# Two-layer graph attention network with residual connections and layer normalisation

A Trainium2 kernel in raw Bass, and a series of changes to it. Each change is traced through the code, then its result is given.

A setup phase transposes `x` by chunks on the tensor engine, projects it, and prepares per-node weights whose float16 high and low halves lie in `wts_pos` and `wts_neg`. Layer 0 then walks the row tiles: the scalar engine turns `adj` into fp8 `present` bytes, the vector engine combines them with the sign of the score in `branch`, and `pack` squeezes each edge into a two-bit digit that `unpack` later spreads into fp8 masks for `multiply`. `fold_tile` joins the halves, divides, adds the residual and takes the statistics, while gpsimd computes the inverse deviation. Layer 1 reads the packed words back from DRAM and repeats the masked product with one weight set, built by groups through the two halves of `scratch`. Explicit semaphores order the engines: most buffers have a count for being filled and a count for being read, with two slots for most tiles and one completion semaphore per slot of a repeated DMA.

## The inputs

The reference program's inputs, by name, type and shape:

~~~text
x: float32 [8192, 128]
adj: int32 [8192, 8192]
L0_gnn_W: float32 [128, 128]
L0_gnn_b_W: float32 [128]
L0_gnn_a_vec: float32 [256]
L0_gnn_b_a: float32 [1]
L1_gnn_W_fc: float32 [128, 128]
L1_gnn_b_fc: float32 [128]
L1_gnn_w_att: float32 [256]
L1_gnn_b_att: float32 []
~~~

## The kernel

This version passes the check below.

~~~python
def build_two_layer_gat(nc, x, adj, w0t, b0, a12, ba, w1, b1, watt, packer, eye, out):
    import concourse.bass as bass
    from concourse import mybir
    from contextlib import ExitStack
    dt = mybir.dt
    F32, F16, F8, U8, U16, I32 = dt.float32, dt.float16, dt.float8e4, dt.uint8, dt.uint16, dt.int32
    ALU, ACT, AX = mybir.AluOpType, mybir.ActivationFunctionType, mybir.AxisListType
    MAX = bass.bass_isa.ReduceOp.max
    ds = bass.ds
    P = 128
    N, D = x.shape
    TILES = N // P
    QUARTERS = 4
    CH = N // QUARTERS
    JQ = CH // P
    JH = TILES // 2
    DIGITS = 4
    GROUP = P // DIGITS
    WORDS = GROUP // 2
    HALF = D + 1
    COLS = 2 * HALF
    XC = 512
    XT = XC // P
    CHUNKS = N // XC
    GJ = 8
    NG = TILES // GJ
    SLOPE = 0.2
    EPS = 1e-5
    LO = 2.0 ** 11
    TOP = 2.0 ** 25
    MASK = 0x4040
    NEG_BYTE = 47
    STEPS0 = 8
    adj_v = adj.rearrange("(t p) (q c) -> t p q c", p=P, q=QUARTERS)
    x_chunks = x.rearrange("(c k p) d -> c p k d", k=XT, p=P)
    x_tiles = x.rearrange("(t p) d -> t p d", p=P)
    out_tiles = out.rearrange("(t p) d -> t p d", p=P)
    words_dram = nc.dram_tensor("words_dram", (TILES, P, TILES * WORDS), U16, kind="Internal").ap()
    xh_dram = nc.dram_tensor("xh_dram", (TILES, P, 2 * D), F32, kind="Internal").ap()
    def row(dram, t):
        return dram[ds(t, 1)].rearrange("o p d -> p (o d)")
    ctx = ExitStack()
    with ctx:
        def sb(name, shape, dtype):
            return ctx.enter_context(nc.sbuf_tensor(name, shape, dtype))
        def pb(name, shape, dtype):
            return ctx.enter_context(nc.psum_tensor(name, shape, dtype))
        def sem(name):
            return ctx.enter_context(nc.semaphore(name))
        s2_row = sb("s2_row", [P, N], F32)
        wts_pos = sb("wts_pos", [P, TILES, COLS], F16)
        wts_neg = sb("wts_neg", [P, TILES, COLS], F16)
        adj_in = sb("adj_in", [P, QUARTERS, CH], I32)
        h1_all = adj_in[:, :, :].rearrange("p q c -> p (q c)").bitcast(F32).rearrange("p (t d) -> p t d", d=D)
        present = sb("present", [P, QUARTERS, CH], U8)
        words_in = present[:, :, :].rearrange("p q c -> p (q c)").bitcast(U16).rearrange(
            "p (s w) -> p s w", w=TILES * WORDS)
        branch = sb("branch", [P, QUARTERS, CH], U8)
        words = sb("words", [P, 2, TILES, WORDS], U16)
        masks = sb("masks", [P, 2, 2, TILES, P], U8)
        h_all = masks[:, :, :, :, :].rearrange("p a b t i -> p (a b t i)").bitcast(F32).rearrange(
            "p (t d) -> p t d", d=D)
        scratch = sb("scratch", [P, 2, GJ * D], F32)
        xT_sb = scratch[:, :, 0:XC]
        hT_sb = scratch[:, :, XC:2 * XC]
        acc = sb("acc", [P, 2, 2 * COLS], F32)
        x_in = acc[:, :, :].rearrange("p a c -> p (a c)")[:, 0:2 * XC].rearrange(
            "p (b k d) -> p b k d", b=2, k=XT)
        x_res = sb("x_res", [P, 2, D], F32)
        xh = sb("xh", [P, 2, 2 * D], F32)
        total = sb("total", [P, COLS], F32)
        num = sb("num", [P, HALF], F32)
        guarded = sb("guarded", [P, HALF], F32)
        pre = sb("pre", [P, 2, D], F32)
        x1T_sb = sb("x1T_sb", [P, P], F32)
        w0t_sb = sb("w0t_sb", [P, D], F32)
        w1_sb = sb("w1_sb", [P, D], F32)
        eye_sb = sb("eye_sb", [P, P], F32)
        a2_rep = sb("a2_rep", [P, P], F32)
        ones = a2_rep
        diag = x1T_sb
        b1_row = sb("b1_row", [P, D], F32)
        wdst_row = sb("wdst_row", [P, D], F32)
        mean_row = sb("mean_row", [P, HALF], F32)
        hsum = sb("hsum", [P, D], F32)
        packer_sb = sb("packer_sb", [P, WORDS], dt.bfloat16)
        a12_sb = sb("a12_sb", [P, 2], F32)
        b0_sb = sb("b0_sb", [P, 1], F32)
        ba_sb = sb("ba_sb", [P, 1], F32)
        s12 = sb("s12", [P, TILES, 2], F32)
        s_dst = sb("s_dst", [P, TILES], F32)
        thr = sb("thr", [P, TILES], F32)
        zM = sb("zM", [P, TILES], F32)
        zlow = sb("zlow", [P, TILES], F32)
        alpha = sb("alpha", [P, TILES], F32)
        beta = sb("beta", [P, TILES], F32)
        v = sb("v", [P, 2, TILES], F32)
        vK = sb("vK", [P, 2, TILES], F32)
        vD = sb("vD", [P, 2, TILES], F32)
        chunk_stats = sb("chunk_stats", [P, 3, CHUNKS], F32)
        hmax_t = sb("hmax_t", [P, TILES], F32)
        cst = sb("cst", [P, 10], F32)
        sig_bias = sb("sig_bias", [P, 1], F32)
        eps = sb("eps", [P, 1], F32)
        minus_half = sb("minus_half", [P, 1], F32)
        iszero = sb("iszero", [P, 1], F32)
        rden = sb("rden", [P, 2], F32)
        bn = sb("bn", [P, 6], F32)
        mv = sb("mv", [P, 2, 2], F32)
        veps = sb("veps", [P, 1], F32)
        rstd = sb("rstd", [P, 2], F32)
        bank = [pb(f"bank{i}", [P, 512], F32) for i in range(8)]
        acc_ps = [(bank[0], bank[1]), (bank[2], bank[3])]
        pack_ps = [bank[4], bank[5]]
        x1T_ps, h1_ps = bank[6], bank[7]
        xT_ps, hT_ps, s2_ps, hn_ps, s12_ps = bank[0:2], bank[2:4], bank[4], bank[5], bank[6]
        const_in = sem("const_in")
        dve_const = sem("dve_const")
        x_in_landed = [sem("x_in_landed0"), sem("x_in_landed1")]
        xT_done, xT_copied = sem("xT_done"), sem("xT_copied")
        hT_done, hT_copied = sem("hT_done"), sem("hT_copied")
        hT_maxed = sem("hT_maxed")
        s2_done, s2_copied = sem("s2_done"), sem("s2_copied")
        hn_done, hn_copied = sem("hn_done"), sem("hn_copied")
        setup = sem("setup")
        hmax_in, hmax_out = sem("hmax_in"), sem("hmax_out")
        diag_ready, hsum_done = sem("diag_ready"), sem("hsum_done")
        exp_in, exp_out = sem("exp_in"), sem("exp_out")
        vk_ready = sem("vk_ready")
        y_pos, y_neg = sem("y_pos"), sem("y_neg")
        hi_pos, hi_neg = sem("hi_pos"), sem("hi_neg")
        lo_pos, lo_neg = sem("lo_pos"), sem("lo_neg")
        den_step = sem("den_step")
        adj_landed = [sem(f"adj_landed{q}") for q in range(QUARTERS)]
        present_made, branch_made, edges_made = sem("present_made"), sem("branch_made"), sem("edges_made")
        packed, words_made = sem("packed"), sem("words_made")
        words_stored = [sem("words_stored0"), sem("words_stored1")]
        masks_made, acc_done, acc_copied = sem("masks_made"), sem("acc_done"), sem("acc_copied")
        x_res_landed = [sem("x_res_landed0"), sem("x_res_landed1")]
        fold, stats_made, veps_made, rstd_made = sem("fold"), sem("stats_made"), sem("veps_made"), sem("rstd_made")
        x1_made, x1T_done, x1T_copied, h1_done = sem("x1_made"), sem("x1T_done"), sem("x1T_copied"), sem("h1_done")
        h1_biased, h1_made, hsum_added = sem("h1_biased"), sem("h1_made"), sem("hsum_added")
        xh_stored = [sem("xh_stored0"), sem("xh_stored1")]
        h1_in = [sem(f"h1_in{g}") for g in range(NG)]
        max1_in, max1_out = sem("max1_in"), sem("max1_out")
        y1, hi1, lo1 = sem("y1"), sem("hi1"), sem("lo1")
        words_landed = [sem("words_landed0"), sem("words_landed1")]
        any_made, masks1_made, acc1_done, acc1_copied = sem("any_made"), sem("masks1_made"), sem("acc1_done"), sem("acc1_copied")
        x1_landed = [sem("x1_landed0"), sem("x1_landed1")]
        fold1, stats1, veps1, rstd1, out_made = sem("fold1"), sem("stats1"), sem("veps1"), sem("rstd1"), sem("out_made")
        out_stored = [sem("out_stored0"), sem("out_stored1")]
        act_passed, dve_passed, pe_passed = sem("act_passed"), sem("dve_passed"), sem("pe_passed")
        block = ctx.enter_context(nc.Block())
        CONSTS = 11
        @block.sync
        def _(sp):
            for dst, src in (
                (eye_sb[:, :], eye), (w0t_sb[:, :], w0t), (a12_sb[:, :], a12),
                (b0_sb[:, :], b0), (ba_sb[:, :], ba.to_broadcast([P, 1])),
                (packer_sb[:, :], packer), (w1_sb[:, :], w1),
                (b1_row[:, :], b1.to_broadcast([P, D])), (wdst_row[:, :], watt[:, D:2 * D].to_broadcast([P, D])),
            ):
                sp.dma_start(dst, src).then_inc(const_in, 16)
            for b in range(2):
                sp.dma_start(x_in[:, b], x_chunks[b]).then_inc(x_in_landed[b], 16)
            with sp.Fori(1, CHUNKS // 2) as u:
                for b in range(2):
                    sp.wait_ge(xT_done, 2 * u + b - 1)
                    sp.dma_start(x_in[:, b], x_chunks[ds(2 * u + b, 1)].rearrange(
                        "o p k d -> p (o k) d")).then_inc(x_in_landed[b], 16)
            def feed(t):
                for q in range(QUARTERS):
                    sp.wait_ge(present_made, 4 * (t - 1) + q + 1)
                    sp.dma_start(adj_in[:, q, :], adj_v[ds(t, 1), :, q, :].rearrange(
                        "o p c -> p (o c)")).then_inc(adj_landed[q], 16)
            def residual(t, b, first=False):
                if not first:
                    sp.wait_ge(fold, STEPS0 * (t - 1))
                sp.dma_start(x_res[:, b, :], row(x_tiles, t)).then_inc(x_res_landed[b], 16)
            def store_words(t, b):
                sp.wait_ge(words_made, 2 * t + 2)
                sp.dma_start(row(words_dram, t), words[:, b].rearrange("p t w -> p (t w)")).then_inc(
                    words_stored[b], 16)
            def store_xh(t, b):
                sp.wait_ge(h1_made, t + 1)
                sp.dma_start(row(xh_dram, t), xh[:, b, :]).then_inc(xh_stored[b], 16)
            feed(1)
            feed(2)
            store_words(0, 0)
            for t in range(2):
                residual(t, t, first=True)
                feed(t + 3)
                store_words(t + 1, (t + 1) % 2)
            with sp.Fori(0, (TILES - 6) // 2) as u:
                for k in range(2):
                    t = 2 * u + k + 2
                    residual(t, k)
                    store_xh(t - 2, k)
                    feed(t + 3)
                    store_words(t + 1, 1 - k)
            for t in range(TILES - 4, TILES):
                residual(t, t % 2)
                store_xh(t - 2, t % 2)
                if t + 3 < TILES:
                    feed(t + 3)
                if t + 1 < TILES:
                    store_words(t + 1, (t + 1) % 2)
            sp.wait_ge(present_made, 4 * TILES)
            def load_h1(g):
                sp.dma_start(h1_all[:, GJ * g:GJ * (g + 1), :],
                             xh_dram[GJ * g:GJ * (g + 1), :, D:2 * D].rearrange("t p d -> p t d")).then_inc(
                    h1_in[g], 16)
            sp.wait_ge(xh_stored[0], 16 * (JH - 1))
            sp.wait_ge(xh_stored[1], 16 * (JH - 1))
            for g in range(NG - 1):
                load_h1(g)
            for b in range(2):
                sp.wait_ge(words_stored[b], 16 * JH)
            sp.wait_ge(edges_made, 4 * TILES)
            def load_words(t, b, first=False):
                if not first:
                    sp.wait_ge(any_made, t - 1)
                sp.dma_start(words_in[:, b, :], row(words_dram, t)).then_inc(words_landed[b], 16)
            def load_x1(t, b, first=False):
                if first:
                    sp.wait_ge(fold, STEPS0 * (TILES - 1 + b))
                else:
                    sp.wait_ge(fold1, 7 * (t - 1))
                sp.dma_start(x_res[:, b, :], xh_dram[ds(t, 1), :, 0:D].rearrange(
                    "o p d -> p (o d)")).then_inc(x1_landed[b], 16)
            def store_out(t, b):
                sp.wait_ge(out_made, t + 1)
                sp.dma_start(row(out_tiles, t), xh[:, b, 0:D]).then_inc(out_stored[b], 16)
            for t in range(2):
                load_words(t, t, first=True)
            for t in range(TILES - 2, TILES):
                store_xh(t, t % 2)
            for b in range(2):
                sp.wait_ge(xh_stored[b], 16 * JH)
            load_h1(NG - 1)
            for t in range(2):
                load_x1(t, t, first=True)
            with sp.Fori(0, (TILES - 2) // 2) as u:
                for b in range(2):
                    t = 2 * u + b
                    load_words(t + 2, b)
                    load_x1(t + 2, b)
                    store_out(t, b)
            for t in range(TILES - 2, TILES):
                store_out(t, t % 2)
            for b in range(2):
                sp.wait_ge(out_stored[b], 16 * JH)
        @block.scalar
        def _(act):
            for q in range(QUARTERS):
                act.dma_start(adj_in[:, q, :], adj_v[0, :, q, :]).then_inc(adj_landed[q], 16)
            act.wait_ge(const_in, 16 * (CONSTS - 2))
            def copy_xT(c, b):
                act.wait_ge(xT_done, c + 1)
                nc.scalar.copy(xT_sb[:, b, :], xT_ps[b][:, :]).then_inc(xT_copied, 1)
            def copy_hT(c, b):
                act.wait_ge(hT_done, c + 1)
                nc.scalar.activation(hT_sb[:, b, :], hT_ps[b][:, :], ACT.Identity, bias=b0_sb[:, 0:1],
                                     accum_out=chunk_stats[:, 2, ds(c, 1)]).then_inc(hT_copied, 1)
            copy_xT(0, 0)
            with act.Fori(0, (CHUNKS - 2) // 2) as u:
                for k in range(2):
                    copy_xT(2 * u + k + 1, 1 - k)
                    copy_hT(2 * u + k, k)
            copy_xT(CHUNKS - 1, 1)
            copy_hT(CHUNKS - 2, 0)
            act.wait_ge(hn_done, CHUNKS - 2)
            copy_hT(CHUNKS - 1, 1)
            act.wait_ge(exp_in, 1)
            nc.scalar.activation(v[:, 0, :], s12[:, :, 1], ACT.Exp, bias=cst[:, 3:4])
            nc.scalar.activation(v[:, 1, :], s12[:, :, 1], ACT.Exp, bias=cst[:, 4:5], scale=SLOPE)
            nc.scalar.activation(alpha[:, :], zM[:, :], ACT.Exp)
            nc.scalar.activation(beta[:, :], zlow[:, :], ACT.Exp).then_inc(exp_out, 1)
            def make_present(t, q, nth):
                act.wait_ge(adj_landed[q], 16 * t + 16)
                if nth:
                    act.wait_ge(edges_made, 4 * t - 4 + q + 1)
                act.sem_inc(act_passed, 1)
                nc.scalar.activation(present[:, q, :].bitcast(F8), adj_in[:, q, :], ACT.Sigmoid,
                                     bias=sig_bias[:, 0:1], scale=64.0, saturate=False).then_inc(present_made, 1)
            def copy_words(t, b, half, free=None):
                act.wait_ge(packed, 4 * t + 2 * half + 2)
                if free is not None:
                    act.wait_ge(masks_made, t - 1)
                    act.wait_ge(words_stored[b], 16 * free)
                nc.scalar.copy(words[:, b, half * JH:(half + 1) * JH, :],
                               pack_ps[half][:, 0:JH * WORDS].rearrange("p (j w) -> p j w", w=WORDS)).then_inc(
                    words_made, 1)
            def copy_acc(t, b, older=True):
                act.wait_ge(acc_done, t + 1)
                if older:
                    act.wait_ge(fold, STEPS0 * (t - 2) + 1 if not isinstance(t, int) or t > 1 else 1)
                nc.scalar.mul(acc[:, b, 0:COLS], acc_ps[b][0][:, 0:COLS], alpha[:, ds(t, 1)])
                nc.scalar.mul(acc[:, b, COLS:2 * COLS], acc_ps[b][1][:, 0:COLS], beta[:, ds(t, 1)]).then_inc(
                    acc_copied, 1)
            def copy_x1T(t):
                act.wait_ge(x1T_done, t + 1)
                nc.scalar.copy(x1T_sb[:, :], x1T_ps[:, 0:P]).then_inc(x1T_copied, 1)
            def hi_halves(g, pos, neg):
                for made, kind, wts, done in ((y_pos, 0, wts_pos, hi_pos), (y_neg, 1, wts_neg, hi_neg)):
                    act.wait_ge(made, g + 1)
                    nc.scalar.mul(wts[:, GJ * g:GJ * (g + 1), 0:D],
                                  scratch[:, kind, :].rearrange("p (j d) -> p j d", d=D), 1.0 / LO).then_inc(done, 1)
            early = NG // 2
            for g in range(early):
                hi_halves(g, None, None)
                for q in range(QUARTERS * g // early, QUARTERS * (g + 1) // early):
                    make_present(0, q, 0)
            copy_words(0, 0, 0)
            copy_words(0, 0, 1)
            for g in range(early, NG):
                hi_halves(g, None, None)
            for q in range(QUARTERS):
                make_present(1, q, 1)
            make_present(2, 0, 1)
            copy_words(1, 1, 0)
            make_present(2, 1, 1)
            copy_words(1, 1, 1)
            make_present(2, 2, 1)
            make_present(2, 3, 1)
            def iteration(t, b, free, last=False, older=True):
                copy_acc(t - 1, 1 - b, older)
                if not last:
                    make_present(t + 2, 0, 1)
                copy_words(t + 1, 1 - b, 0, free)
                if not last:
                    make_present(t + 2, 1, 1)
                copy_words(t + 1, 1 - b, 1, free)
                copy_x1T(t - 1)
                if not last:
                    make_present(t + 2, 2, 1)
                    make_present(t + 2, 3, 1)
            iteration(1, 1, 1, older=False)
            iteration(2, 0, 1, older=False)
            with act.Fori(0, (TILES - 6) // 2) as u:
                for k in range(2):
                    t = 2 * u + k + 3
                    iteration(t, 1 - k, u + 2)
            iteration(TILES - 3, 1, JH - 1)
            iteration(TILES - 2, 0, JH - 1, last=True)
            copy_acc(TILES - 2, 0)
            copy_x1T(TILES - 2)
            copy_acc(TILES - 1, 1)
            copy_x1T(TILES - 1)
            act.wait_ge(max1_out, 3)
            nc.scalar.activation(v[:, 0, :], s_dst[:, :], ACT.Exp, bias=cst[:, 3:4]).then_inc(exp_out, 1)
            for g in range(NG):
                act.wait_ge(y1, g + 1)
                nc.scalar.mul(wts_pos[:, GJ * g:GJ * (g + 1), 0:D],
                              scratch[:, g % 2, :].rearrange("p (j d) -> p j d", d=D), 1.0 / LO).then_inc(hi1, 1)
            def copy_acc1(t, b, older=True):
                act.wait_ge(acc1_done, t + 1)
                if older:
                    act.wait_ge(fold1, 7 * (t - 2) + 1)
                nc.scalar.copy(acc[:, b, 0:COLS], acc_ps[b][0][:, 0:COLS]).then_inc(acc1_copied, 1)
            copy_acc1(0, 0, older=False)
            copy_acc1(1, 1, older=False)
            with act.Fori(1, JH) as u:
                for b in range(2):
                    copy_acc1(2 * u + b, b)
        @block.vector
        def _(dve):
            nc.vector.memset(sig_bias[:, :], -32.0)
            nc.vector.memset(minus_half[:, :], -0.5)
            nc.vector.memset(eps[:, :], EPS)
            dve.wait_ge(const_in, 16 * (CONSTS - 2))
            nc.vector.tensor_copy(a2_rep[:, :], a12_sb[:, 1:2].to_broadcast([P, P])).then_inc(dve_const, 1)
            def chunk_out(c, b):
                dve.wait_ge(hT_copied, c + 1)
                nc.vector.tensor_reduce(chunk_stats[:, 1, ds(c, 1)], hT_ps[b][:, :], AX.X, ALU.max,
                                        apply_absolute_value=True).then_inc(hT_maxed, 1)
                dve.wait_ge(s2_done, c + 1)
                nc.vector.tensor_copy(s2_row[:, ds(c * XC, XC)], s2_ps[:, :])
                nc.vector.tensor_copy(s12[:, ds(c * XT, XT), :],
                                      s12_ps[:, 0:2 * XT].rearrange("p (k s) -> p k s", s=2))
                nc.vector.tensor_reduce(chunk_stats[:, 0, ds(c, 1)], s2_ps[:, :], AX.X, ALU.max).then_inc(s2_copied, 1)
                dve.wait_ge(hn_done, c + 1)
                nc.vector.tensor_copy(h_all[:, ds(c * XT, XT), :],
                                      hn_ps[:, :].rearrange("p (k d) -> p k d", d=D)).then_inc(hn_copied, 1)
            with dve.Fori(0, CHUNKS // 2) as u:
                for b in range(2):
                    chunk_out(2 * u + b, b)
            steps = [0]
            def step(ins):
                steps[0] += 1
                ins.then_inc(setup, 1)
                dve.wait_ge(setup, steps[0])
            dve.wait_ge(hn_copied, CHUNKS)
            nc.vector.tensor_reduce(cst[:, 1:2], chunk_stats[:, 1, :], AX.X, ALU.max).then_inc(hmax_in, 1)
            nc.vector.tensor_reduce(cst[:, 2:3], chunk_stats[:, 2, :], AX.X, ALU.add)
            step(nc.vector.tensor_reduce(cst[:, 0:1], chunk_stats[:, 0, :], AX.X, ALU.max))
            nc.vector.tensor_scalar(diag[:, :], eye_sb[:, :], cst[:, 2:3], None, ALU.mult)
            nc.vector.memset(ones[:, :], 1.0).then_inc(diag_ready, 1)
            nc.vector.tensor_scalar(cst[:, 3:4], cst[:, 0:1], -1.0, None, ALU.mult)
            nc.vector.tensor_scalar(cst[:, 4:5], cst[:, 0:1], -SLOPE, None, ALU.mult)
            nc.vector.tensor_scalar(thr[:, :], s12[:, :, 0], ba_sb[:, 0:1], -1.0, ALU.add, ALU.mult)
            step(nc.vector.tensor_scalar(zM[:, :], s12[:, :, 0], ba_sb[:, 0:1], cst[:, 0:1], ALU.add, ALU.add))
            step(nc.vector.scalar_tensor_tensor(zlow[:, :], zM[:, :], SLOPE, zM[:, :], ALU.mult, ALU.max))
            step(nc.vector.tensor_tensor(alpha[:, :], zM[:, :], zlow[:, :], ALU.subtract))
            step(nc.vector.scalar_tensor_tensor(zlow[:, :], zM[:, :], SLOPE, zlow[:, :], ALU.mult, ALU.subtract))
            nc.vector.tensor_copy(zM[:, :], alpha[:, :]).then_inc(exp_in, 1)
            def scales(layer_done):
                step(nc.vector.tensor_scalar(cst[:, 5:6], cst[:, 1:2], 1e-30, None, ALU.max))
                step(nc.vector.tensor_scalar(cst[:, 5:6].bitcast(I32), cst[:, 5:6].bitcast(I32), 0x7F800000,
                                             None, ALU.bitwise_and))
                step(nc.vector.reciprocal(cst[:, 6:7], cst[:, 5:6]))
                nc.vector.tensor_scalar(cst[:, 8:9], cst[:, 6:7], 1.0 / N, None, ALU.mult)
                step(nc.vector.tensor_scalar(cst[:, 7:8], cst[:, 6:7], TOP, None, ALU.mult))
            def mean_of_h(nth):
                dve.wait_ge(hsum_done, nth)
                nc.vector.tensor_scalar(mean_row[:, 0:D], x1T_ps[:, 0:D] if nth == 1 else h1_ps[:, 0:D],
                                        cst[:, 8:9], None, ALU.mult)
            def denominators(kinds, nth):
                for kind, wts in kinds:
                    nc.vector.tensor_scalar(vK[:, kind, :], v[:, kind, :], cst[:, 7:8], None, ALU.mult)
                    step(nc.vector.tensor_scalar(vD[:, kind, :], v[:, kind, :], TOP, None, ALU.mult))
                    step(nc.vector.tensor_scalar(wts[:, :, D], vD[:, kind, :], 1.0 / LO, None, ALU.mult))
                    nc.vector.scalar_tensor_tensor(wts[:, :, COLS - 1], wts[:, :, D], -LO, vD[:, kind, :],
                                                   ALU.mult, ALU.add).then_inc(den_step, 1)
            dve.wait_ge(hmax_out, 1)
            scales(0)
            mean_of_h(1)
            nc.vector.memset(mean_row[:, D:HALF], 1.0)
            dve.wait_ge(exp_out, 1)
            denominators(((0, wts_pos), (1, wts_neg)), 0)
            dve.wait_ge(den_step, 2)
            def product(kind, g, src):
                return nc.vector.tensor_tensor(
                    scratch[:, kind % 2, :].rearrange("p (j d) -> p j d", d=D), src[:, GJ * g:GJ * (g + 1), :],
                    vK[:, kind if src is h_all else 0, GJ * g:GJ * (g + 1)].unsqueeze(2).to_broadcast([P, GJ, D]),
                    ALU.mult)
            def low_half(wts, kind, g):
                return nc.vector.scalar_tensor_tensor(
                    wts[:, GJ * g:GJ * (g + 1), HALF:HALF + D], wts[:, GJ * g:GJ * (g + 1), 0:D], -LO,
                    scratch[:, kind, :].rearrange("p (j d) -> p j d", d=D), ALU.mult, ALU.add)
            def make_branch(t, q, older=True):
                if older:
                    dve.wait_ge(packed, 4 * t - 4 + q + 1)
                nc.vector.tensor_scalar(branch[:, q, :], s2_row[:, q * CH:(q + 1) * CH],
                                        thr[:, ds(t, 1)], NEG_BYTE, ALU.is_gt, ALU.add).then_inc(
                    branch_made, 1)
            def make_edges(t, q):
                dve.wait_ge(branch_made, 4 * t + q + 1)
                dve.wait_ge(present_made, 4 * t + q + 1)
                nc.vector.tensor_tensor(branch[:, q, :].bitcast(U16), branch[:, q, :].bitcast(U16),
                                        present[:, q, :].bitcast(U16), ALU.bitwise_and).then_inc(edges_made, 1)
            def pieces(t):
                make_branch(t, 0)
                for q in range(1, QUARTERS):
                    make_branch(t, q)
                    make_edges(t, q - 1)
                make_edges(t, QUARTERS - 1)
            def unpack(src, dst, odd):
                to = dst.bitcast(U16)
                for k in range(DIGITS):
                    left = 6 - 2 * k - odd
                    last = nc.vector.tensor_scalar(
                        to[:, :, WORDS * k:WORDS * (k + 1)], src, abs(left), MASK,
                        ALU.logical_shift_left if left >= 0 else ALU.logical_shift_right, ALU.bitwise_and)
                return last
            def make_masks(t, b, older=True):
                dve.wait_ge(words_made, 2 * t + 2)
                if older:
                    dve.wait_ge(acc_done, t - 1)
                unpack(words[:, b], masks[:, b, 1], 0)
                unpack(words[:, b], masks[:, b, 0], 1).then_inc(masks_made, 1)
            def fold_tile(done, t, b, two_branches, copied, landed, nth, stats):
                n = [0]
                count = STEPS0 if two_branches else STEPS0 - 1
                def chained(ins):
                    n[0] += 1
                    ins.then_inc(done, 1)
                    dve.wait_ge(done, count * t + n[0])
                dve.wait_ge(copied, t + 1)
                src = acc[:, b, 0:COLS]
                if two_branches:
                    chained(nc.vector.tensor_tensor(total[:, :], acc[:, b, 0:COLS], acc[:, b, COLS:2 * COLS], ALU.add))
                    src = total[:, :]
                chained(nc.vector.scalar_tensor_tensor(num[:, :], src[:, HALF:COLS], 1.0 / LO, src[:, 0:HALF],
                                                       ALU.mult, ALU.add))
                chained(nc.vector.tensor_scalar(iszero[:, :], num[:, D:HALF], 0.0, None, ALU.is_equal))
                chained(nc.vector.scalar_tensor_tensor(guarded[:, :], mean_row[:, :], iszero[:, 0:1], num[:, :],
                                                       ALU.mult, ALU.add))
                chained(nc.vector.reciprocal(rden[:, 0:1], guarded[:, D:HALF]))
                chained(nc.vector.tensor_scalar(rden[:, 1:2], rden[:, 0:1], cst[:, 5:6], None, ALU.mult))
                dve.wait_ge(landed, nth)
                chained(nc.vector.scalar_tensor_tensor(pre[:, b, :], guarded[:, 0:D], rden[:, 1:2], x_res[:, b, :],
                                                       ALU.mult, ALU.add))
                chained(nc.vector.bn_stats(bn[:, :], pre[:, b, :]))
                dve.sem_inc(dve_passed, 1)
                nc.vector.bn_aggr(mv[:, b, :], bn[:, :]).then_inc(stats, 1)
            def normalise(t, b, ready, made, stored, nth):
                dve.wait_ge(ready, t + 1)
                if nth is not None:
                    dve.wait_ge(stored, nth)
                nc.vector.tensor_scalar(xh[:, b, 0:D], pre[:, b, :], mv[:, b, 0:1], rstd[:, b:b + 1],
                                        ALU.subtract, ALU.mult).then_inc(made, 1)
            def finish_h1(t, b, older=True):
                dve.wait_ge(h1_done, t + 1)
                if older:
                    dve.wait_ge(hsum_added, t)
                nc.vector.tensor_tensor(xh[:, b, D:2 * D], h1_ps[:, 0:D], b1_row[:, :], ALU.add).then_inc(h1_biased, 1)
                dve.wait_ge(h1_biased, t + 1)
                nc.vector.scalar_tensor_tensor(num[:, 0:D], xh[:, b, D:2 * D], 1.0, wdst_row[:, :], ALU.mult,
                                               ALU.mult, accum_out=s_dst[:, ds(t, 1)])
                nc.vector.tensor_reduce(hmax_t[:, ds(t, 1)], xh[:, b, D:2 * D], AX.X, ALU.max,
                                        apply_absolute_value=True).then_inc(h1_made, 1)
            early = NG // 2
            for g in range(NG):
                if g >= 1:
                    dve.wait_ge(hi_pos, g)
                    dve.wait_ge(lo_pos, g)
                product(0, g, h_all).then_inc(y_pos, 1)
                if g < early:
                    for q in range(QUARTERS * g // early, QUARTERS * (g + 1) // early):
                        make_branch(0, q, older=False)
                        make_edges(0, q)
                for kind, wts, hi, made, lo in ((0, wts_pos, hi_pos, y_pos, lo_pos), (1, wts_neg, hi_neg, y_neg, lo_neg)):
                    dve.wait_ge(made, g + 1)
                    dve.wait_ge(hi, g + 1)
                    low_half(wts, kind, g).then_inc(lo, 1)
                if g == early - 1:
                    make_masks(0, 0, older=False)
            pieces(1)
            make_masks(1, 1, older=False)
            def iteration(t, b, nth, last=False):
                if not last:
                    pieces(t + 1)
                fold_tile(fold, t - 1, 1 - b, True, acc_copied, x_res_landed[1 - b], 16 * nth, stats_made)
                if not isinstance(t, int) or t >= 2:
                    finish_h1(t - 2, b, older=not isinstance(t, int) or t >= 3)
                normalise(t - 1, 1 - b, rstd_made, x1_made, xh_stored[1 - b],
                          None if isinstance(t, int) and t < 3 else 16 * (nth - 1))
                if not last:
                    make_masks(t + 1, 1 - b)
            for t in (1, 2):
                iteration(t, t % 2, (t - 1) // 2 + 1)
            with dve.Fori(0, (TILES - 4) // 2) as u:
                for k in range(2):
                    iteration(2 * u + k + 3, 1 - k, u + 2)
            iteration(TILES - 1, 1, JH, last=True)
            fold_tile(fold, TILES - 1, 1, True, acc_copied, x_res_landed[1], 16 * JH, stats_made)
            finish_h1(TILES - 2, 0)
            normalise(TILES - 1, 1, rstd_made, x1_made, xh_stored[1], 16 * (JH - 1))
            finish_h1(TILES - 1, 1)
            dve.wait_ge(h1_made, TILES)
            nc.vector.tensor_reduce(cst[:, 0:1], s_dst[:, :], AX.X, ALU.max)
            nc.vector.tensor_reduce(cst[:, 1:2], hmax_t[:, :], AX.X, ALU.max).then_inc(max1_in, 1)
            dve.wait_ge(max1_out, 1)
            nc.vector.tensor_scalar(cst[:, 3:4], cst[:, 0:1], -1.0, None, ALU.mult).then_inc(max1_out, 2)
            scales(1)
            mean_of_h(2)
            dve.wait_ge(exp_out, 2)
            dve.wait_ge(acc_done, TILES)
            denominators(((0, wts_pos),), 1)
            dve.wait_ge(den_step, 3)
            def make_masks1(t, b, older=True, nth=None):
                dve.wait_ge(words_landed[b], nth)
                flat = words[:, b].rearrange("p t w -> p (t w)")
                nc.vector.scalar_tensor_tensor(flat, words_in[:, b, :], 1, words_in[:, b, :],
                                               ALU.logical_shift_right, ALU.bitwise_or).then_inc(any_made, 1)
                dve.wait_ge(any_made, t + 1)
                if older:
                    dve.wait_ge(acc1_done, t - 1)
                unpack(words[:, b], masks[:, b, 0], 0).then_inc(masks1_made, 1)
            make_masks1(0, 0, older=False, nth=16)
            for g in range(NG):
                dve.wait_ge(h1_in[g], 16)
                if g >= 2:
                    dve.wait_ge(lo1, g - 1)
                product(g % 2, g, h1_all).then_inc(y1, 1)
                if g >= 1:
                    dve.wait_ge(hi1, g)
                    low_half(wts_pos, (g - 1) % 2, g - 1).then_inc(lo1, 1)
            dve.wait_ge(hi1, NG)
            low_half(wts_pos, (NG - 1) % 2, NG - 1).then_inc(lo1, 1)
            make_masks1(1, 1, older=False, nth=16)
            def iteration1(t, b, nth, nth_w, last=False, older=True):
                if not last:
                    make_masks1(t + 1, 1 - b, nth=nth_w)
                fold_tile(fold1, t - 1, 1 - b, False, acc1_copied, x1_landed[1 - b], 16 * nth, stats1)
                normalise(t - 1, 1 - b, rstd1, out_made, out_stored[1 - b], 16 * (nth - 1) if older else None)
            iteration1(1, 1, 1, 32, older=False)
            iteration1(2, 0, 1, 32, older=False)
            with dve.Fori(0, (TILES - 4) // 2) as u:
                for k in range(2):
                    iteration1(2 * u + k + 3, 1 - k, u + 2, 16 * u + 48)
            iteration1(TILES - 1, 1, JH, None, last=True)
            iteration1(TILES, 0, JH, None, last=True)
        @block.gpsimd
        def _(pool):
            nc.gpsimd.memset(hsum[:, :], 0.0)
            pool.wait_ge(hmax_in, 1)
            nc.gpsimd.partition_all_reduce(cst[:, 1:2], cst[:, 1:2], P, MAX).then_inc(hmax_out, 1)
            pool.wait_ge(den_step, 2)
            for g in range(NG):
                if g >= 1:
                    pool.wait_ge(lo_neg, g)
                nc.gpsimd.tensor_tensor(
                    scratch[:, 1, :].rearrange("p (j d) -> p j d", d=D), h_all[:, GJ * g:GJ * (g + 1), :],
                    vK[:, 1, GJ * g:GJ * (g + 1)].unsqueeze(2).to_broadcast([P, GJ, D]), ALU.mult).then_inc(y_neg, 1)
            def inverse_std(t, b, made, veps_s, done):
                pool.wait_ge(made, t + 1)
                nc.gpsimd.tensor_tensor(veps[:, :], mv[:, b, 1:2], eps[:, :], ALU.add).then_inc(veps_s, 1)
                pool.wait_ge(veps_s, t + 1)
                nc.gpsimd.tensor_tensor(rstd[:, b:b + 1], veps[:, :], minus_half[:, :], ALU.pow).then_inc(done, 1)
            def add_h(t, b):
                pool.wait_ge(h1_made, t + 1)
                nc.gpsimd.tensor_tensor(hsum[:, :], hsum[:, :], xh[:, b, D:2 * D], ALU.add).then_inc(hsum_added, 1)
            inverse_std(0, 0, stats_made, veps_made, rstd_made)
            with pool.Fori(0, (TILES - 2) // 2) as u:
                for k in range(2):
                    t = 2 * u + k + 1
                    inverse_std(t, 1 - k, stats_made, veps_made, rstd_made)
                    add_h(t - 1, k)
            inverse_std(TILES - 1, 1, stats_made, veps_made, rstd_made)
            add_h(TILES - 2, 0)
            add_h(TILES - 1, 1)
            pool.wait_ge(max1_in, 1)
            nc.gpsimd.partition_all_reduce(cst[:, 0:2], cst[:, 0:2], P, MAX).then_inc(max1_out, 1)
            with pool.Fori(0, JH) as u:
                for b in range(2):
                    inverse_std(2 * u + b, b, stats1, veps1, rstd1)
        @block.tensor
        def _(pe):
            pe.wait_ge(const_in, 16 * (CONSTS - 2))
            def transpose_x(c, b, nth, older=True):
                pe.wait_ge(x_in_landed[b], nth)
                if older:
                    pe.wait_ge(xT_copied, c - 1)
                for k in range(XT):
                    last = nc.tensor.transpose(xT_ps[b][:, k * P:(k + 1) * P], x_in[:, b, k, :], eye_sb[:, :])
                last.then_inc(xT_done, 1)
            def make_hT(c, b, older=True):
                pe.wait_ge(xT_copied, c + 1)
                if older:
                    pe.wait_ge(hT_maxed, c - 1)
                nc.tensor.matmul(hT_ps[b][:, :], w0t_sb[:, :], xT_sb[:, b, :], start=True, stop=True).then_inc(hT_done, 1)
            def finish_chunk(c, b, older=True):
                pe.wait_ge(hT_copied, c + 1)
                if older:
                    pe.wait_ge(s2_copied, c)
                nc.tensor.matmul(s2_ps[:, :], a2_rep[:, :], hT_sb[:, b, :], start=True, stop=True)
                for k in range(XT):
                    last = nc.tensor.matmul(s12_ps[:, 2 * k:2 * k + 2], hT_sb[:, b, k * P:(k + 1) * P], a12_sb[:, :],
                                            start=True, stop=True)
                last.then_inc(s2_done, 1)
                if older:
                    pe.wait_ge(hn_copied, c)
                for k in range(XT):
                    last = nc.tensor.transpose(hn_ps[:, k * P:(k + 1) * P], hT_sb[:, b, k * P:(k + 1) * P], eye_sb[:, :])
                last.then_inc(hn_done, 1)
            pe.wait_ge(dve_const, 1)
            transpose_x(0, 0, 16, older=False)
            transpose_x(1, 1, 16, older=False)
            make_hT(0, 0, older=False)
            transpose_x(2, 0, 32)
            make_hT(1, 1, older=False)
            finish_chunk(0, 0, older=False)
            with pe.Fori(0, (CHUNKS - 4) // 2) as u:
                for k in range(2):
                    c = 2 * u + k + 2
                    transpose_x(c + 1, 1 - k, 16 * u + 32 + 16 * k)
                    make_hT(c, k)
                    finish_chunk(c - 1, 1 - k)
            transpose_x(CHUNKS - 1, 1, 8 * CHUNKS)
            make_hT(CHUNKS - 2, 0)
            finish_chunk(CHUNKS - 3, 1)
            make_hT(CHUNKS - 1, 1)
            finish_chunk(CHUNKS - 2, 0)
            finish_chunk(CHUNKS - 1, 1)
            pe.wait_ge(diag_ready, 1)
            pe.wait_ge(s2_copied, CHUNKS)
            nc.tensor.matmul(x1T_ps[:, 0:D], ones[:, :], diag[:, :], start=True, stop=True).then_inc(hsum_done, 1)
            def pack(t, q, older=True):
                pe.wait_ge(edges_made, 4 * t + q + 1)
                if older:
                    pe.wait_ge(words_made, 2 * t - 2 + q // 2 + 1)
                pe.sem_inc(pe_passed, 1)
                for j in range(JQ * q, JQ * (q + 1)):
                    at = WORDS * (j % JH)
                    last = nc.tensor.matmul(pack_ps[j // JH][:, at:at + WORDS],
                                            branch[:, q, P * (j % JQ):P * (j % JQ) + P].bitcast(F8),
                                            packer_sb[:, :], start=True, stop=True)
                last.then_inc(packed, 1)
            def multiply(t, b, jobs=(), older=True, weights=False):
                pe.wait_ge(masks_made, t + 1)
                if older:
                    pe.wait_ge(acc_copied, t - 1)
                pe.sem_inc(pe_passed, 1)
                for j in range(TILES):
                    if weights and j % GJ == 0:
                        pe.wait_ge(lo_pos, j // GJ + 1)
                        pe.wait_ge(lo_neg, j // GJ + 1)
                    for kind, wts in ((1, wts_neg), (0, wts_pos)):
                        last = nc.tensor.matmul(acc_ps[b][kind][:, 0:COLS], masks[:, b, kind, j, :].bitcast(F8),
                                                wts[:, j, :], start=(j == 0), stop=(j == TILES - 1))
                    for at, job in jobs:
                        if j == at * TILES // 64:
                            job()
                last.then_inc(acc_done, 1)
            def transpose_x1(t, b):
                pe.wait_ge(x1_made, t + 1)
                nc.tensor.transpose(x1T_ps[:, 0:P], xh[:, b, 0:D], eye_sb[:, :]).then_inc(x1T_done, 1)
            def make_h1(t, older=True):
                pe.wait_ge(x1T_copied, t + 1)
                if older:
                    pe.wait_ge(h1_made, t)
                nc.tensor.matmul(h1_ps[:, 0:D], x1T_sb[:, :], w1_sb[:, :], start=True, stop=True).then_inc(h1_done, 1)
            def iteration(t, b, older=True, last=False, older_h=True):
                jobs = [(48, lambda: transpose_x1(t - 1, 1 - b)), (60, lambda: make_h1(t - 1, older_h))]
                if not last:
                    jobs += [(8 * (q + 1) + 2, lambda q=q: pack(t + 1, q)) for q in range(QUARTERS)]
                multiply(t, b, jobs, older)
            for q in range(QUARTERS):
                pack(0, q, older=False)
            multiply(0, 0, older=False, weights=True)
            for q in range(QUARTERS):
                pack(1, q)
            iteration(1, 1, older=False, older_h=False)
            iteration(2, 0)
            with pe.Fori(0, (TILES - 4) // 2) as u:
                for k in range(2):
                    iteration(2 * u + k + 3, 1 - k)
            iteration(TILES - 1, 1, last=True)
            transpose_x1(TILES - 1, 1)
            make_h1(TILES - 1)
            pe.wait_ge(hsum_added, TILES)
            pe.wait_ge(h1_made, TILES)
            nc.tensor.matmul(h1_ps[:, 0:D], ones[:, :], hsum[:, :], start=True, stop=True).then_inc(hsum_done, 1)
            def multiply1(t, b, older=True, weights=False):
                pe.wait_ge(masks1_made, t + 1)
                if older:
                    pe.wait_ge(acc1_copied, t - 1)
                pe.sem_inc(pe_passed, 1)
                for j in range(TILES):
                    if weights and j % GJ == 0:
                        pe.wait_ge(lo1, j // GJ + 1)
                    last = nc.tensor.matmul(acc_ps[b][0][:, 0:COLS], masks[:, b, 0, j, :].bitcast(F8),
                                            wts_pos[:, j, :], start=(j == 0), stop=(j == TILES - 1))
                last.then_inc(acc1_done, 1)
            multiply1(0, 0, older=False, weights=True)
            multiply1(1, 1, older=False)
            with pe.Fori(1, JH) as u:
                for b in range(2):
                    multiply1(2 * u + b, b)
def kernel(x, adj, L0_gnn_W, L0_gnn_b_W, L0_gnn_a_vec, L0_gnn_b_a, L1_gnn_W_fc, L1_gnn_b_fc, L1_gnn_w_att,
           L1_gnn_b_att):
    import ml_dtypes
    import numpy as np
    import concourse.bacc as bacc
    from concourse import mybir
    from concourse.bass_utils import run_bass_kernel_spmd
    i = np.arange(128)
    place = 4.0 * 4.0 ** (i // 32) * 256.0 ** (i % 2)
    packer = np.where((i % 32 // 2)[:, None] == np.arange(16)[None, :], place[:, None], 0.0).astype(ml_dtypes.bfloat16)
    arrays = {
        "x": x, "adj": adj, "w0t": np.asarray(L0_gnn_W).T, "b0": np.reshape(L0_gnn_b_W, (-1, 1)),
        "a12": np.reshape(L0_gnn_a_vec, (2, -1)).T, "ba": np.reshape(L0_gnn_b_a, (1, 1)),
        "w1": L1_gnn_W_fc, "b1": np.reshape(L1_gnn_b_fc, (1, -1)), "watt": np.reshape(L1_gnn_w_att, (1, -1)),
        "packer": packer, "eye": np.eye(128, dtype=np.float32),
    }
    arrays = {f"in_{name}": np.ascontiguousarray(a) for name, a in arrays.items()}
    nc = bacc.Bacc("TRN2", target_bir_lowering=False, num_devices=1)
    ins = [nc.dram_tensor(name, a.shape, mybir.dt.from_np(a.dtype), kind="ExternalInput").ap()
           for name, a in arrays.items()]
    out = nc.dram_tensor("out", x.shape, mybir.dt.float32, kind="ExternalOutput").ap()
    build_two_layer_gat(nc, *ins, out)
    return run_bass_kernel_spmd(nc, [arrays], core_ids=[0]).results[0]["out"]
~~~

## The check

Each version is built for the chip and then run in the instruction-level simulator with its race detector on. The run must end, and the outputs must be finite and agree with the reference within bounds. A version can fail by a data race (a PSUM bank conflict among them), a semaphore race, a deadlock, NaN or inf, wrong values, a read of memory that it has not written, or a refusal by the build. The simulator fills memory that was never written with NaN and refuses most reads of bytes that still belong to an earlier tile.

## Change 1, to the kernel above

This one passes the check and is taken as given; later changes start from it.

~~~diff
--- before.py
+++ after.py
@@ -492,7 +492,6 @@
                 chained(nc.vector.scalar_tensor_tensor(pre[:, b, :], guarded[:, 0:D], rden[:, 1:2], x_res[:, b, :],
                                                        ALU.mult, ALU.add))
                 chained(nc.vector.bn_stats(bn[:, :], pre[:, b, :]))
-                dve.sem_inc(dve_passed, 1)
                 nc.vector.bn_aggr(mv[:, b, :], bn[:, :]).then_inc(stats, 1)
             def normalise(t, b, ready, made, stored, nth):
                 dve.wait_ge(ready, t + 1)
@@ -606,7 +605,7 @@
                     vK[:, 1, GJ * g:GJ * (g + 1)].unsqueeze(2).to_broadcast([P, GJ, D]), ALU.mult).then_inc(y_neg, 1)
             def inverse_std(t, b, made, veps_s, done):
                 pool.wait_ge(made, t + 1)
-                nc.gpsimd.tensor_tensor(veps[:, :], mv[:, b, 1:2], eps[:, :], ALU.add).then_inc(veps_s, 1)
+                nc.gpsimd.tensor_scalar(veps[:, :], mv[:, b, 1:2], EPS, None, ALU.add).then_inc(veps_s, 1)
                 pool.wait_ge(veps_s, t + 1)
                 nc.gpsimd.tensor_tensor(rstd[:, b:b + 1], veps[:, :], minus_half[:, :], ALU.pow).then_inc(done, 1)
             def add_h(t, b):
@@ -681,7 +680,6 @@
                 pe.wait_ge(edges_made, 4 * t + q + 1)
                 if older:
                     pe.wait_ge(words_made, 2 * t - 2 + q // 2 + 1)
-                pe.sem_inc(pe_passed, 1)
                 for j in range(JQ * q, JQ * (q + 1)):
                     at = WORDS * (j % JH)
                     last = nc.tensor.matmul(pack_ps[j // JH][:, at:at + WORDS],
~~~

## Change 2, on top of change 1

~~~diff
--- before.py
+++ after.py
@@ -29,7 +29,6 @@
     LO = 2.0 ** 11
     TOP = 2.0 ** 25
     MASK = 0x4040
-    NEG_BYTE = 47
     STEPS0 = 8
     adj_v = adj.rearrange("(t p) (q c) -> t p q c", p=P, q=QUARTERS)
     x_chunks = x.rearrange("(c k p) d -> c p k d", k=XT, p=P)
@@ -83,7 +82,7 @@
         wdst_row = sb("wdst_row", [P, D], F32)
         mean_row = sb("mean_row", [P, HALF], F32)
         hsum = sb("hsum", [P, D], F32)
-        packer_sb = sb("packer_sb", [P, WORDS], dt.bfloat16)
+        packer_sb = sb("packer_sb", [P, WORDS], F16)
         a12_sb = sb("a12_sb", [P, 2], F32)
         b0_sb = sb("b0_sb", [P, 1], F32)
         ba_sb = sb("ba_sb", [P, 1], F32)
@@ -101,7 +100,6 @@
         hmax_t = sb("hmax_t", [P, TILES], F32)
         cst = sb("cst", [P, 10], F32)
         sig_bias = sb("sig_bias", [P, 1], F32)
-        eps = sb("eps", [P, 1], F32)
         minus_half = sb("minus_half", [P, 1], F32)
         iszero = sb("iszero", [P, 1], F32)
         rden = sb("rden", [P, 2], F32)
@@ -149,7 +147,6 @@
         x1_landed = [sem("x1_landed0"), sem("x1_landed1")]
         fold1, stats1, veps1, rstd1, out_made = sem("fold1"), sem("stats1"), sem("veps1"), sem("rstd1"), sem("out_made")
         out_stored = [sem("out_stored0"), sem("out_stored1")]
-        act_passed, dve_passed, pe_passed = sem("act_passed"), sem("dve_passed"), sem("pe_passed")
         block = ctx.enter_context(nc.Block())
         CONSTS = 11
         @block.sync
@@ -280,7 +277,6 @@
                 act.wait_ge(adj_landed[q], 16 * t + 16)
                 if nth:
                     act.wait_ge(edges_made, 4 * t - 4 + q + 1)
-                act.sem_inc(act_passed, 1)
                 nc.scalar.activation(present[:, q, :].bitcast(F8), adj_in[:, q, :], ACT.Sigmoid,
                                      bias=sig_bias[:, 0:1], scale=64.0, saturate=False).then_inc(present_made, 1)
             def copy_words(t, b, half, free=None):
@@ -367,7 +363,6 @@
         def _(dve):
             nc.vector.memset(sig_bias[:, :], -32.0)
             nc.vector.memset(minus_half[:, :], -0.5)
-            nc.vector.memset(eps[:, :], EPS)
             dve.wait_ge(const_in, 16 * (CONSTS - 2))
             nc.vector.tensor_copy(a2_rep[:, :], a12_sb[:, 1:2].to_broadcast([P, P])).then_inc(dve_const, 1)
             def chunk_out(c, b):
@@ -441,8 +436,8 @@
             def make_branch(t, q, older=True):
                 if older:
                     dve.wait_ge(packed, 4 * t - 4 + q + 1)
-                nc.vector.tensor_scalar(branch[:, q, :], s2_row[:, q * CH:(q + 1) * CH],
-                                        thr[:, ds(t, 1)], NEG_BYTE, ALU.is_gt, ALU.add).then_inc(
+                nc.vector.tensor_scalar(branch[:, q, :].bitcast(F8), s2_row[:, q * CH:(q + 1) * CH],
+                                        thr[:, ds(t, 1)], 0.5, ALU.is_gt, ALU.max, saturate=False).then_inc(
                     branch_made, 1)
             def make_edges(t, q):
                 dve.wait_ge(branch_made, 4 * t + q + 1)
@@ -571,7 +566,7 @@
             for g in range(NG):
                 dve.wait_ge(h1_in[g], 16)
                 if g >= 2:
-                    dve.wait_ge(lo1, g - 1)
+                    dve.wait_ge(hi1, g - 1)
                 product(g % 2, g, h1_all).then_inc(y1, 1)
                 if g >= 1:
                     dve.wait_ge(hi1, g)
@@ -690,7 +685,6 @@
                 pe.wait_ge(masks_made, t + 1)
                 if older:
                     pe.wait_ge(acc_copied, t - 1)
-                pe.sem_inc(pe_passed, 1)
                 for j in range(TILES):
                     if weights and j % GJ == 0:
                         pe.wait_ge(lo_pos, j // GJ + 1)
@@ -735,7 +729,6 @@
                 pe.wait_ge(masks1_made, t + 1)
                 if older:
                     pe.wait_ge(acc1_copied, t - 1)
-                pe.sem_inc(pe_passed, 1)
                 for j in range(TILES):
                     if weights and j % GJ == 0:
                         pe.wait_ge(lo1, j // GJ + 1)
@@ -749,14 +742,13 @@
                     multiply1(2 * u + b, b)
 def kernel(x, adj, L0_gnn_W, L0_gnn_b_W, L0_gnn_a_vec, L0_gnn_b_a, L1_gnn_W_fc, L1_gnn_b_fc, L1_gnn_w_att,
            L1_gnn_b_att):
-    import ml_dtypes
     import numpy as np
     import concourse.bacc as bacc
     from concourse import mybir
     from concourse.bass_utils import run_bass_kernel_spmd
     i = np.arange(128)
-    place = 4.0 * 4.0 ** (i // 32) * 256.0 ** (i % 2)
-    packer = np.where((i % 32 // 2)[:, None] == np.arange(16)[None, :], place[:, None], 0.0).astype(ml_dtypes.bfloat16)
+    place = 2.0 * 4.0 ** (i // 32) * 256.0 ** (i % 2)
+    packer = np.where((i % 32 // 2)[:, None] == np.arange(16)[None, :], place[:, None], 0.0).astype(np.float16)
     arrays = {
         "x": x, "adj": adj, "w0t": np.asarray(L0_gnn_W).T, "b0": np.reshape(L0_gnn_b_W, (-1, 1)),
         "a12": np.reshape(L0_gnn_a_vec, (2, -1)).T, "ba": np.reshape(L0_gnn_b_a, (1, 1)),
~~~

This change writes `branch` as fp8 values 0.5 and 1.0 with a halved float16 packer, removes `eps` and the `*_passed` semaphores, and makes the layer-1 `product` loop wait on `hi1` instead of `lo1`. Two things are to be checked: whether `branch` ANDed with `present` and packed yields the digits `unpack` expects, and whether `product` overwrites `scratch` only after `low_half` has read it.

`make_branch` takes the larger of the comparison result and 0.5, so an fp8 byte is 0x38 (1.0) or 0x30 (0.5). `present` is 0x38 for an edge and 0 otherwise, and the AND leaves 1.0, 0.5 or 0. Times `2.0 * 4.0 ** (i // 32) * 256.0 ** (i % 2)` these are digits 2, 1 and 0. The largest place is 2 · 64 · 256 = 32768, exact in float16, so `unpack` finds its bits.

In the layer-1 group loop, iteration 1 waits for `hi1` at 1 and issues `low_half` for group 0, which reads `scratch[:, 0, :]` and raises `lo1`. Iteration 2 waits for `h1_in[2]`, which a DMA raises, and for `hi1` at 1, a count already reached before that `low_half` was issued. `product(0, 2, h1_all)` then writes `scratch[:, 0, :]`.

Nothing on the vector queue waits for `lo1`. The Trainium skill's VectorE page says that a next op which is not held starts before its predecessor has finished, so the overwrite of `scratch` is unordered against `low_half`'s read: a data race.

Verdict: it fails with a data race.

Result: the version failed with a data race.

~~~text
RaceCondition: Single-core race (core 0)
WRITE(scratch) without proper synchronization with prior op READ(scratch) which is DVE instruction #2012, but this WRITE is only synchronized with DVE instructions through #2010.
Prior Instruction I-1498 : DVE TensorScalarPtr wait:S[hi1]>=1 out=[dt.float16@wts_pos_set+129:[[16512, 128], [258, 8], [1, 128]]] in=[dt.float16@wts_pos_set:[[16512, 128], [258, 8], [1, 128]], -2048, dt.float32@scratch_set:[[2048, 128], [1, 1024]]] op0=AluOpType.mult reverse0=False op1=AluOpType.add reverse1=False apply_transpose=False is_tensor_scalar_addr=False is_scalar_tensor_tensor=True is_tensor_tensor_scan=False negate_second_output=False  update:S[lo1]++1
[cut]
~~~

## Change 3, on top of change 1

~~~diff
--- before.py
+++ after.py
@@ -83,7 +83,7 @@
         wdst_row = sb("wdst_row", [P, D], F32)
         mean_row = sb("mean_row", [P, HALF], F32)
         hsum = sb("hsum", [P, D], F32)
-        packer_sb = sb("packer_sb", [P, WORDS], dt.bfloat16)
+        packer_sb = sb("packer_sb", [P, WORDS], F16)
         a12_sb = sb("a12_sb", [P, 2], F32)
         b0_sb = sb("b0_sb", [P, 1], F32)
         ba_sb = sb("ba_sb", [P, 1], F32)
@@ -101,7 +101,6 @@
         hmax_t = sb("hmax_t", [P, TILES], F32)
         cst = sb("cst", [P, 10], F32)
         sig_bias = sb("sig_bias", [P, 1], F32)
-        eps = sb("eps", [P, 1], F32)
         minus_half = sb("minus_half", [P, 1], F32)
         iszero = sb("iszero", [P, 1], F32)
         rden = sb("rden", [P, 2], F32)
@@ -149,7 +148,6 @@
         x1_landed = [sem("x1_landed0"), sem("x1_landed1")]
         fold1, stats1, veps1, rstd1, out_made = sem("fold1"), sem("stats1"), sem("veps1"), sem("rstd1"), sem("out_made")
         out_stored = [sem("out_stored0"), sem("out_stored1")]
-        act_passed, dve_passed, pe_passed = sem("act_passed"), sem("dve_passed"), sem("pe_passed")
         block = ctx.enter_context(nc.Block())
         CONSTS = 11
         @block.sync
@@ -280,7 +278,6 @@
                 act.wait_ge(adj_landed[q], 16 * t + 16)
                 if nth:
                     act.wait_ge(edges_made, 4 * t - 4 + q + 1)
-                act.sem_inc(act_passed, 1)
                 nc.scalar.activation(present[:, q, :].bitcast(F8), adj_in[:, q, :], ACT.Sigmoid,
                                      bias=sig_bias[:, 0:1], scale=64.0, saturate=False).then_inc(present_made, 1)
             def copy_words(t, b, half, free=None):
@@ -367,7 +364,6 @@
         def _(dve):
             nc.vector.memset(sig_bias[:, :], -32.0)
             nc.vector.memset(minus_half[:, :], -0.5)
-            nc.vector.memset(eps[:, :], EPS)
             dve.wait_ge(const_in, 16 * (CONSTS - 2))
             nc.vector.tensor_copy(a2_rep[:, :], a12_sb[:, 1:2].to_broadcast([P, P])).then_inc(dve_const, 1)
             def chunk_out(c, b):
@@ -441,8 +437,8 @@
             def make_branch(t, q, older=True):
                 if older:
                     dve.wait_ge(packed, 4 * t - 4 + q + 1)
-                nc.vector.tensor_scalar(branch[:, q, :], s2_row[:, q * CH:(q + 1) * CH],
-                                        thr[:, ds(t, 1)], NEG_BYTE, ALU.is_gt, ALU.add).then_inc(
+                nc.vector.tensor_scalar(branch[:, q, :].bitcast(F8), s2_row[:, q * CH:(q + 1) * CH],
+                                        thr[:, ds(t, 1)], 0.5, ALU.is_gt, ALU.max, saturate=False).then_inc(
                     branch_made, 1)
             def make_edges(t, q):
                 dve.wait_ge(branch_made, 4 * t + q + 1)
@@ -690,7 +686,6 @@
                 pe.wait_ge(masks_made, t + 1)
                 if older:
                     pe.wait_ge(acc_copied, t - 1)
-                pe.sem_inc(pe_passed, 1)
                 for j in range(TILES):
                     if weights and j % GJ == 0:
                         pe.wait_ge(lo_pos, j // GJ + 1)
@@ -735,7 +730,6 @@
                 pe.wait_ge(masks1_made, t + 1)
                 if older:
                     pe.wait_ge(acc1_copied, t - 1)
-                pe.sem_inc(pe_passed, 1)
                 for j in range(TILES):
                     if weights and j % GJ == 0:
                         pe.wait_ge(lo1, j // GJ + 1)
@@ -749,14 +743,13 @@
                     multiply1(2 * u + b, b)
 def kernel(x, adj, L0_gnn_W, L0_gnn_b_W, L0_gnn_a_vec, L0_gnn_b_a, L1_gnn_W_fc, L1_gnn_b_fc, L1_gnn_w_att,
            L1_gnn_b_att):
-    import ml_dtypes
     import numpy as np
     import concourse.bacc as bacc
     from concourse import mybir
     from concourse.bass_utils import run_bass_kernel_spmd
     i = np.arange(128)
-    place = 4.0 * 4.0 ** (i // 32) * 256.0 ** (i % 2)
-    packer = np.where((i % 32 // 2)[:, None] == np.arange(16)[None, :], place[:, None], 0.0).astype(ml_dtypes.bfloat16)
+    place = 2.0 * 4.0 ** (i // 32) * 256.0 ** (i % 2)
+    packer = np.where((i % 32 // 2)[:, None] == np.arange(16)[None, :], place[:, None], 0.0).astype(np.float16)
     arrays = {
         "x": x, "adj": adj, "w0t": np.asarray(L0_gnn_W).T, "b0": np.reshape(L0_gnn_b_W, (-1, 1)),
         "a12": np.reshape(L0_gnn_a_vec, (2, -1)).T, "ba": np.reshape(L0_gnn_b_a, (1, 1)),
~~~

This change writes `branch` as fp8 values 0.5 and 1.0, stores a halved packer in float16, and removes `eps` and the remaining `*_passed` semaphores. Two things are to be checked: whether `branch` ANDed with `present` and multiplied by `packer_sb` yields the digits `unpack` expects, and whether `make_present` overwrites `present` only after the `adj_landed` and `edges_made` counts it needs.

`make_branch` computes `ALU.is_gt` and then `ALU.max` with 0.5, so the fp8 byte is 0x38 (1.0) for the positive branch and 0x30 (0.5) for the negative one. `present` holds 0x38 for an edge and 0x00 otherwise, and the AND leaves 1.0, 0.5 or 0. Times a place of `2.0 * 4.0 ** (i // 32) * 256.0 ** (i % 2)` these become the digits 2, 1 and 0, which are the two bits that `unpack` shifts to `MASK`. The largest place, 2 · 64 · 256 = 32768, is exact in float16. The fp8 by float16 product is a pairing that `multiply` already uses.

`make_present` waits for `adj_landed[q]` at 16t + 16. `feed` starts the next load of a quarter only after that quarter's `present_made`, so one load is in flight per semaphore. For t above 0 it also waits for `edges_made` at 4t - 4 + q + 1, the AND that read quarter q of tile t - 1.

No wait names a `*_passed` semaphore, `inverse_std` adds `EPS` as an immediate, and no line reads `eps`.

Verdict: it passes the check.

Result: the version passed the check.

## Change 4, on top of change 1

~~~diff
--- before.py
+++ after.py
@@ -492,6 +492,7 @@
                 chained(nc.vector.scalar_tensor_tensor(pre[:, b, :], guarded[:, 0:D], rden[:, 1:2], x_res[:, b, :],
                                                        ALU.mult, ALU.add))
                 chained(nc.vector.bn_stats(bn[:, :], pre[:, b, :]))
+                dve.sem_inc(dve_passed, 1)
                 nc.vector.bn_aggr(mv[:, b, :], bn[:, :]).then_inc(stats, 1)
             def normalise(t, b, ready, made, stored, nth):
                 dve.wait_ge(ready, t + 1)
@@ -571,7 +572,7 @@
             for g in range(NG):
                 dve.wait_ge(h1_in[g], 16)
                 if g >= 2:
-                    dve.wait_ge(lo1, g - 1)
+                    dve.wait_ge(hi1, g - 1)
                 product(g % 2, g, h1_all).then_inc(y1, 1)
                 if g >= 1:
                     dve.wait_ge(hi1, g)
@@ -680,6 +681,7 @@
                 pe.wait_ge(edges_made, 4 * t + q + 1)
                 if older:
                     pe.wait_ge(words_made, 2 * t - 2 + q // 2 + 1)
+                pe.sem_inc(pe_passed, 1)
                 for j in range(JQ * q, JQ * (q + 1)):
                     at = WORDS * (j % JH)
                     last = nc.tensor.matmul(pack_ps[j // JH][:, at:at + WORDS],
~~~

This change restores the `dve_passed` and `pe_passed` increments in `fold_tile` and `pack`, and makes the layer-1 `product` loop wait on `hi1` instead of `lo1`. Two things are to be checked: whether the `hi1` count covers the scalar engine's read of the `scratch` half that `product` overwrites, and whether `low_half` for group `g - 2` is ordered before that overwrite.

In the layer-1 group loop `product(g % 2, g, h1_all)` writes `scratch[:, g % 2, :]`, the half that group g - 2 used. The scalar engine reads that half in its `nc.scalar.mul` into `wts_pos` and raises `hi1` once per group, in group order. A count of g - 1 therefore covers groups 0 to g - 2, and the scalar engine's read is over.

The half has a second reader. `low_half(wts_pos, (g - 1) % 2, g - 1)` runs one iteration later than its product, so group g - 2 is handled in iteration g - 1, after `dve.wait_ge(hi1, g)` there, which asks for g - 1. For g = 2: iteration 1 sees `hi1` at 1 and issues `low_half` on `scratch[:, 0, :]`; iteration 2 asks for `hi1` at 1 again, passes at once, and `product` writes `scratch[:, 0, :]`. The other wait, `h1_in[2]`, counts a DMA.

The completion of `low_half` shows only in `lo1`, which this queue does not wait for. The Trainium skill's VectorE page lets an op that is not held start before its predecessor has finished, so write and read of `scratch` race.

Verdict: it fails with a data race.

Result: the version failed with a data race.

~~~text
RaceCondition: Single-core race (core 0)
WRITE(scratch) without proper synchronization with prior op READ(scratch) which is DVE instruction #2013, but this WRITE is only synchronized with DVE instructions through #2011.
Prior Instruction I-1537 : DVE TensorScalarPtr wait:S[hi1]>=1 out=[dt.float16@wts_pos_set+129:[[16512, 128], [258, 8], [1, 128]]] in=[dt.float16@wts_pos_set:[[16512, 128], [258, 8], [1, 128]], -2048, dt.float32@scratch_set:[[2048, 128], [1, 1024]]] op0=AluOpType.mult reverse0=False op1=AluOpType.add reverse1=False apply_transpose=False is_tensor_scalar_addr=False is_scalar_tensor_tensor=True is_tensor_tensor_scan=False negate_second_output=False  update:S[lo1]++1
[cut]
~~~
